# A change to a kernel

A Trainium2 kernel in raw Bass. Each change is traced through the code before it is run; then its result is given, and at the end why.

## The inputs

From the reference program:

~~~python
kernel_name = 'mk_adj_resnorm_d1_adj_r2_491d62'
_drawn_inputs = setup_inputs
def setup_inputs(seed: int=0):
    np.random.seed(seed)
    _w = jnp.asarray
    def _rec_inputs():
        import jax
        import jax.numpy as jnp
        _gk = jax.random.key(seed)
        x = -1.394e-06 + 0.9999 * jax.random.normal(jax.random.fold_in(_gk, 1), (8192, 256), jnp.float32)
        _w = (1.0 + jnp.arange(8192, dtype=jnp.float32)) ** (-0.5)
        _w = _w / _w.mean()
        _pij = jnp.clip(0.000244141 * _w[:, None] * _w[None, :], 0.0, 1.0)
        _a = jax.random.uniform(jax.random.fold_in(_gk, 2), (8192, 8192)) < _pij
        adj = _a.astype(jnp.int32)
        return (x, adj)
    x, adj = _rec_inputs()
    def _L0_gnn_setup():
        import jax, jax.numpy as jnp
        import numpy as np
        N = 4096
        IN_F = 256
        OUT_F = 256
        ALPHA = 0.2
        NEG_BIG = -9000000000000000.0
        key = jax.random.key(seed)
        k1, k2, k3, k4 = jax.random.split(key, 4)
        adjacency = jax.random.randint(k1, (N, N), 0, 2, dtype=jnp.int32)
        features = jax.random.normal(k2, (N, IN_F), dtype=jnp.float32)
        W = jax.random.normal(k3, (IN_F, OUT_F), dtype=jnp.float32) * (1.0 / np.sqrt(IN_F))
        attn = jax.random.normal(k4, (2 * OUT_F, 1), dtype=jnp.float32) * 0.05
        return {'adjacency': adjacency, 'features': features, 'W': W, 'attn': attn}
    _L0_gnn_all = _L0_gnn_setup()
    _L0_gnn_in = {k: v for k, v in _L0_gnn_all.items() if k in ('W', 'attn')}
    del _L0_gnn_all
    return {'x': x, 'adj': adj, 'L0_gnn_W': _L0_gnn_in['W'], 'L0_gnn_attn': _L0_gnn_in['attn']}
def setup_inputs(seed=0):
    import zlib
    import numpy as np
    out = dict(_drawn_inputs(seed))
    spreads = {}
    factors = {}
    for name, (base, spread) in spreads.items():
        noise = np.random.default_rng([zlib.crc32(name.encode()), seed]).standard_normal(out[name].shape)
        drawn = base * np.exp(spread * noise) if base else spread * noise
        out[name] = jnp.asarray(drawn.astype(out[name].dtype))
    for name, factor in factors.items():
        out[name] = (out[name] * factor).astype(out[name].dtype)
    return out
~~~

## The kernel

This version passes the check below. Parts that the changes do not touch are left out, as marked.

~~~python
from contextlib import ExitStack
import math
import numpy as np
import concourse.bass as bass
from concourse import mybir
F32 = mybir.dt.float32
I32 = mybir.dt.int32
U32 = mybir.dt.uint32
BF16 = mybir.dt.bfloat16
ALU = mybir.AluOpType
ACT = mybir.ActivationFunctionType
AX_X = mybir.AxisListType.X
# ... lines 13 to 17 left out
K = 7
ON_PE = 4
BLOCKS = 16
PKS = 2
# ... lines 22 to 28 left out
def gat_resnorm(nc, x, adj, W, attn, out):
    N, D = x.shape
    T = N // P
    C = D // P
    DA = D + 2
    GROUP = 2
    G = T // GROUP
# ... lines 36 to 45 left out
    out_tiles = out.rearrange("(t p) d -> p t d", p=P)
    haug = nc.dram_tensor("haug", (N + 1, DA), F32).ap()
    s2_row = nc.dram_tensor("s2_row", (T, P), F32).ap()
    haug_groups = haug[0:N, :].rearrange("(g u p) d -> p g u d", p=P, u=GROUP)
    with ExitStack() as ctx:
# ... lines 51 to 60 left out
        def sem(name):
            return ctx.enter_context(nc.semaphore(name))
        X = sb("X", [P, T, D], F32)
# ... lines 64 to 66 left out
        GATH = sb("GATH", [P, RING, K * DA], F32)
# ... lines 68 to 70 left out
        diag = sb("diag", [P, 2, 4, P], F32)
        PART = sb("PART", [P, 2, GROUP, D], F32)
        Y = sb("Y", [P, 2, GROUP, D], F32)
# ... lines 74 to 85 left out
        gate = small(8)
# ... lines 87 to 97 left out
        stats = small(6 * GROUP).rearrange("p (u c) -> p u c", u=GROUP)
        mean_var = small(4 * GROUP).rearrange("p (b u c) -> p b u c", b=2, u=GROUP)
        veps = small(GROUP)
        rstd = small(2 * GROUP).rearrange("p (b u) -> p b u", b=2)
        eps = small(GROUP)
        last_degree = small(1)
        minus_half = small(GROUP)
        gath_flat = GATH[:].rearrange("p r f -> p (r f)")
        HBS = 8
        HB = [gath_flat[:, b * GROUP * DA:(b + 1) * GROUP * DA].rearrange("p (u d) -> p u d", u=GROUP)
              for b in range(HBS)]
        at = HBS * GROUP * DA
        XT = [gath_flat[:, at + b * GROUP * D:at + (b + 1) * GROUP * D] for b in range(2)]
        at += 2 * GROUP * D
        x_sum = gath_flat[:, at:at + GROUP * D].rearrange("p (u d) -> p u d", u=GROUP)
        at += GROUP * D
        W_T_flat = gath_flat[:, at:at + C * D]
        W_T = W_T_flat.rearrange("p (o k) -> p o k", o=C)
# ... lines 116 to 120 left out
        y_flat = Y[:].rearrange("p b u d -> p (b u d)")
# ... lines 122 to 127 left out
        TH = T // 2
# ... lines 129 to 142 left out
        probsT = [diag[:, b, :, :].rearrange("p a b -> p (a b)") for b in range(2)]
        d16_flat = D16[:].rearrange("p k q -> p (k q)")
        heavyT = d16_flat[0:T, 0:2 * P].bitcast(F32)
        before = d16_flat[:, 2 * P:4 * P].bitcast(F32)
# ... lines 147 to 176 left out
        MG = 6
# ... lines 178 to 203 left out
        xT_ps = [ps(f"xT_ps{b}", [P, GROUP * D]) for b in range(2)]
        acc = ps("acc", [P, 2, 512])
# ... lines 206 to 209 left out
        proj = [acc, spare]
# ... lines 211 to 239 left out
        scan_steps = sem("scan_steps")
        gathered = [sem(f"gathered{r}") for r in range(RING)]
        pool_gated = sem("pool_gated")
        logit_steps = sem("logit_steps")
        exp_ready = sem("exp_ready")
        weight_steps = sem("weight_steps")
        diag_ready = sem("diag_ready")
        part_steps = sem("part_steps")
        sum_ready = sem("sum_ready")
        agg_ready = sem("agg_ready")
        elu_ready = sem("elu_ready")
        y_steps = sem("y_steps")
# ... lines 252 to 257 stand in the diff
        first_marked = sem("first_marked")
        bits_steps = sem("bits_steps")
        mid_unpacked = sem("mid_unpacked")
        mid_adj_loaded = sem("mid_adj_loaded")
        mid_spread = sem("mid_spread")
        mid_penalty = sem("mid_penalty")
        mid_half_masked = sem("mid_half_masked")
        mid_masked = sem("mid_masked")
        mid_floored = sem("mid_floored")
        mid_max_steps = sem("mid_max_steps")
        mid_sloped = sem("mid_sloped")
        mid_logged = sem("mid_logged")
        mid_exped = sem("mid_exped")
# ... lines 271 to 335 left out
        def pair_step(j):
            return soft_step(GROUP * j + 1)
        LAST = pair_step(G - 1) + 4
        def softs_at(s):
            return [t for t in range(T) if soft_step(t) == s]
        def pairs_at(s):
            return [j for j in range(G) if pair_step(j) == s]
# ... lines 343 to 367 left out
        PARTS = K - ON_PE
# ... lines 369 to 389 left out
        def _(sp):
            def load_x(i):
                sp.dma_start(X[:, X_CUTS[i]:X_CUTS[i + 1], :], x_tiles[:, X_CUTS[i]:X_CUTS[i + 1], :])\
                    .then_inc(x_loaded[i], 16)
            def load_half(q):
                if q >= 4:
                    sp.wait_ge(counted, q - 3)
                half = (q % 2) * HW
                if q == HALVES - 1:
                    sp.dma_start(ADJ[:, q % 4, 0:QW], adj_tiles[:, T - 1, HW:HW + QW]).then_inc(adj_loaded[q % 4], 16)
                    sp.dma_start(ADJ[:, q % 4, QW:], adj_tiles[:, T - 1, HW + QW:]).then_inc(quarter_loaded, 16)
                    return
                sp.dma_start(ADJ[:, q % 4, :], adj_tiles[:, q // 2, half:half + HW]).then_inc(adj_loaded[q % 4], 16)
            def store(j):
                sp.wait_ge(normed, 2 * (j + 1))
                sp.dma_start(out_tiles[:, GROUP * j:GROUP * (j + 1), :], Y[:, j % 2, :, :])\
                    .then_inc(out_stored[j % 2], 16)
            sp.dma_start(Waug[:, :, 0:D], W.rearrange("(c p) d -> p c d", p=P)).then_inc(params_loaded, 16)
            sp.dma_start(a12_flat, attn.rearrange("(c p) one -> p (c one)", p=P),
                         allow_slow_non_contiguous=True).then_inc(params_loaded, 16)
            load_x(0)
            load_half(0)
            load_half(1)
            load_x(1)
            load_half(2)
            load_half(3)
            load_x(2)
            for q in range(4, HALVES):
                load_half(q)
# ... lines 419 to 429 stand in the diff
            pe.wait_ge(params_loaded, 32)
            pe.wait_ge(ident_ready, 1)
            for o in range(C):
                for k in range(C):
                    done = nc.tensor.transpose(xT_ps[0][:, (o * C + k) * P:(o * C + k + 1) * P],
                                               Waug[:, k, o * P:(o + 1) * P], ident[:])
            done.then_inc(wT_ready, 1)
            pe.wait_ge(wT_copied, 1)
            for k in range(C):
                for o in range(C):
                    done = nc.tensor.matmul(acc[:, 0, 2 * k:2 * k + 2], W_T[:, o, k * P:(k + 1) * P],
                                            a12[:, o, :], start=(o == 0), stop=(o == C - 1))
            done.then_inc(wa_ready, 1)
            pe.wait_ge(waug_ready, 2)
            def transposes(g):
                pe.wait_ge(x_loaded[x_chunk(GROUP * g)], 16)
                if g >= 2:
                    pe.wait_ge(xT_copied, g - 1)
                for u in range(GROUP):
                    for c in range(C):
                        at = (u * C + c) * P
                        done = nc.tensor.transpose(xT_ps[g % 2][:, at:at + P],
                                                   X[:, GROUP * g + u, c * P:(c + 1) * P], ident[:])
                done.then_inc(xT_ready, 1)
            def project(g):
# ... lines 455 to 457 left out
                for u in range(GROUP):
                    for c in range(C):
                        at = (u * C + c) * P
                        done = nc.tensor.matmul(proj[g % 2][:, u, 0:DA], XT[g % 2][:, at:at + P], Waug[:, c, :],
                                                start=(c == 0), stop=(c == C - 1))
                done.then_inc(h_ready, 1)
            def pack(q):
# ... lines 465 to 471 left out
                if half == 0 and s >= PKS:
                    pe.wait_ge(scan_steps, SCAN * (s - PKS) + PLACED)
                if q == 2 * PKS:
                    pe.wait_ge(bits_steps, 1)
                for k in range(BH):
                    if q == HALVES - 1 and k == BH // 2:
                        pe.wait_ge(counted, q + 1)
                    done = nc.tensor.matmul(pk[s % PKS][:], D16[:, k, :],
                                            A16[:, q % 2, k * BW:(k + 1) * BW],
                                            start=(half == 0 and k == 0), stop=(half == 1 and k == BH - 1))
                done.then_inc(packed, 1)
            def slots(t):
# ... lines 484 to 492 stand in the diff
            transposes(0)
            transposes(1)
            for g in range(G):
                project(g)
                if g + 2 < G:
                    transposes(g + 2)
                for q in range(2 * EARLY):
                    if PACK_AFTER[q] == g:
                        pack(q)
            pe.wait_ge(x_summed, G)
            pe.wait_ge(xT_copied, G)
            for c in range(C):
                for u in range(GROUP):
                    done = nc.tensor.matmul(xT_ps[1][:, c:c + 1], x_sum[:, u, c * P:(c + 1) * P], ones,
                                            start=(u == 0), stop=(u == GROUP - 1))
            done.then_inc(mean_x_ready, 1)
            pe.wait_ge(mean_x_copied, 1)
            for c in range(C):
                done = nc.tensor.matmul(xT_ps[1][0:1, 0:D], mean_x[:, c:c + 1], Waug[:, c, 0:D],
                                        start=(c == 0), stop=(c == C - 1))
            done.then_inc(mean_h_ready, 1)
            pe.wait_ge(h_copied, 2 * G)
            nc.tensor.transpose(xT_ps[0][0:T, 0:P], S12[:, :, 1], ident[:]).then_inc(s2_turned, 1)
            def mid_spread_s2(x):
# ... lines 517 to 525 left out
                for t in range(MW // P):
                    row = c * (MW // P) + t
                    done = nc.tensor.matmul(xT_ps[t // 4][:, (t % 4) * P:(t % 4 + 1) * P],
                                            ident[0:T, row:row + 1].broadcast_to([T, P]), s2T,
                                            start=True, stop=True)
                done.then_inc(mid_spread, 1)
            def mid_turn(x):
# ... lines 533 to 537 left out
                for b in range(2):
                    for u in range(4):
                        at = (b * 4 + u) * P
                        done = nc.tensor.transpose(xT_ps[b][:, u * P:(u + 1) * P], mid_probs[:, at:at + P], ident[:])
                    done.then_inc(mid_turned, 1)
            def mid_sums(x):
# ... lines 544 to 548 left out
                for u in range(MW // P):
                    done = nc.tensor.matmul(mid_acc[:], mid_probsT[u // 4][:, (u % 4) * P:(u % 4 + 1) * P],
                                            X[:, c * (MW // P) + u, :], start=(u == 0), stop=(u == MW // P - 1))
                done.then_inc(mid_summed, 1)
            def mid_turn_agg(r):
# ... lines 554 to 556 left out
                for c in range(C):
                    done = nc.tensor.transpose(xT_ps[0][:, c * P:(c + 1) * P], mid_sum[:, c * P:(c + 1) * P], ident[:])
                done.then_inc(mid_agg_turned, 1)
            def mid_project(r):
                pe.wait_ge(mid_agg_copied, r + 1)
                for c in range(C):
                    done = nc.tensor.matmul(mid_acc[:], mid_aggT[:, c * P:(c + 1) * P], Waug[:, c, 0:D],
                                            start=(c == 0), stop=(c == C - 1))
                done.then_inc(mid_h_ready, 1)
# ... lines 566 to 574 left out
            def mid_list(k):
                pe.wait_ge(mid_marked, k + 1)
                for t in range(MG):
                    done = nc.tensor.matmul(list_ps[:, 2 * P:2 * P + 3], mid_marks[:, t, :], mid_ids[:, k * MG + t, :],
                                            start=(k == 0 and t == 0), stop=(k == MT // MG - 1 and t == MG - 1))
                done.then_inc(mid_listed, 1)
# ... lines 581 to 603 left out
            def list_rows(g, half):
                marks = marks_first if known(g) else marks_later
                pe.wait_ge(onehot_ready, 2 * g + half + 1)
                for t in range(TH):
                    done = nc.tensor.matmul(pk[0][:, 0:3], marks[:, t, :], row_ids[:, half * TH + t, :],
                                            start=(half == 0 and t == 0), stop=(half == 1 and t == TH - 1))
                done.then_inc(onehot_used, 1)
# ... lines 611 to 626 left out
            def dense_round(g, more):
                for n in range(NB + 1):
# ... lines 629 to 631 left out
                    if n < NB:
# ... lines 633 to 636 left out
                        for u in range(TB):
                            at = (n * TB + u) * P
                            done = nc.tensor.transpose(xT_ps[n % 2][:, u * P:(u + 1) * P], probs[:, at:at + P],
                                                       ident[:])
                        done.then_inc(probsT_ready, 1)
                    if n >= 1:
# ... lines 643 to 646 left out
                        for u in range(TB):
                            done = nc.tensor.matmul(acc[:, 0, 0:D], probsT[m % 2][:, u * P:(u + 1) * P],
                                                    X[:, m * TB + u, :], start=(m == 0 and u == 0),
                                                    stop=(m == NB - 1 and u == TB - 1))
                        done.then_inc(dense_sum, 1)
                pe.wait_ge(dense_steps, 9 * g + 3)
                for c in range(C):
                    done = nc.tensor.transpose(xT_ps[0][:, c * P:(c + 1) * P], rows_sum[:, c * P:(c + 1) * P],
                                               ident[:])
                done.then_inc(agg_turned, 1)
                pe.wait_ge(dense_steps, 9 * g + 4)
                for c in range(C):
                    done = nc.tensor.matmul(acc[:, 1, 0:D], aggT[:, c * P:(c + 1) * P], Waug[:, c, 0:D],
                                            start=(c == 0), stop=(c == C - 1))
                done.then_inc(h_sum_ready, 1)
            rounds(pe, heavy_rows(pe), rank_rows, dense_round)
        @block.vector
        def _(dve):
# ... lines 665 to 670 left out
            for k in range(BH):
                dve.tensor_scalar(D16[:, k, :], ident[:], 2.0 ** -k, None, ALU.mult).then_inc(d16_ready, 1)
# ... lines 673 to 675 left out
            for k in range(C):
                dve.tensor_copy(Waug[:, k, D:DA], acc[:, 0, 2 * k:2 * k + 2]).then_inc(waug_ready, 1)
# ... lines 678 to 682 left out
            def copy_h(g):
# ... lines 684 to 686 left out
                dve.tensor_copy(S12[:, GROUP * g:GROUP * (g + 1), :], proj[g % 2][:, :, D:DA]).then_inc(h_copied, 1)
                dve.tensor_copy(HB[g % HBS], proj[g % 2][:, :, 0:DA]).then_inc(h_copied, 1)
            def scan_max(s):
# ... lines 690 to 692 left out
                dve.memset(gate[:, 0:1], 0.0)
# ... lines 694 to 696 left out
            def mark_first(q):
# ... lines 698 to 700 left out
                if q == 1:
                    dve.wait_ge(first_marked, 2)
                    dve.tensor_scalar(degree[:, 0, 1:2], degree[:, 0, 1:2], HALF_SCALE, None, ALU.mult)\
                        .then_inc(first_degree, 1)
            def keep_bits():
                dve.tensor_scalar(first_words, pk[0][:], 2.0 ** (BLOCKS - 1), None, ALU.mult).then_inc(bits_steps, 1)
# ... lines 707 to 720 left out
            def scan_places(s):
                dve.wait_ge(scan_steps, SCAN * s + MAXED)
                dve.memset(gate[:, 1:2], 0.0)
                dve.max_index(places, vals[:, 0:FOUND], pk[s % PKS][:]).then_inc(scan_steps, 1)
            def scan_ids(s):
# ... lines 726 to 729 left out
                dve.tensor_tensor(vals[:, FOUND:], vals[:, 0:FOUND], lead.bitcast(F32), ALU.subtract)\
# ... lines 731 to 735 left out
                dve.scalar_tensor_tensor(out=score.rearrange("p (a b) -> p a b", a=2),
                                         in0=expo.rearrange("p (a b) -> p a b", a=2), scalar=float(BW),
                                         in1=places.unsqueeze(1).broadcast_to([P, 2, FOUND]),
                                         op0=ALU.mult, op1=ALU.subtract).then_inc(scan_steps, 1)
                dve.wait_ge(scan_steps, SCAN * s + 6)
                dve.memset(gate[:, 6:7], 0.0)
                dve.max(best, score).then_inc(scan_steps, 1)
                dve.wait_ge(scan_steps, SCAN * s + 7)
                dve.tensor_scalar(score[:, 0:FOUND], best, -1.0, float(BW * ZERO_BITS), ALU.mult, ALU.add)\
# ... lines 745 to 747 left out
                dve.tensor_scalar(pens[:, r, 1:K], best[:, 1:K], NO_EDGE, NEG_BIG, ALU.is_le, ALU.mult)\
# ... lines 749 to 751 left out
            def soft_logits(t):
# ... lines 753 to 759 left out
                dve.scalar_tensor_tensor(out=lz, in0=z, scalar=SLOPE, in1=z, op0=ALU.mult,
# ... lines 761 to 766 left out
            def soft_weights(t):
# ... lines 768 to 771 left out
                dve.tensor_scalar(weight, expd[:, b, :], rden[:, 0:1], None, ALU.mult).then_inc(weight_steps, 1)
                dve.wait_ge(weight_steps, WEIGHTS * t + 2)
                if t >= 2:
                    dve.wait_ge(sum_ready, t - 1)
                dve.tensor_tensor(diag[:, b, 0:ON_PE, :], ident[:].unsqueeze(1).broadcast_to([P, ON_PE, P]),
                                  weight[:, 0:ON_PE].unsqueeze(2).broadcast_to([P, ON_PE, P]), ALU.mult)\
                    .then_inc(diag_ready, 1)
                part = PART[:, j % 2, b, :]
                for k in range(ON_PE, K):
                    rows = GATH[:, r, k * DA:k * DA + D]
                    if k == ON_PE:
                        dve.tensor_scalar(part, rows, weight[:, k:k + 1], None, ALU.mult).then_inc(part_steps, 1)
                    else:
                        dve.wait_ge(part_steps, PARTS * t + k - ON_PE)
                        dve.scalar_tensor_tensor(out=part, in0=rows, scalar=weight[:, k:k + 1], in1=part,
                                                 op0=ALU.mult, op1=ALU.add).then_inc(part_steps, 1)
            def aggregate(j):
                dve.wait_ge(sum_ready, 2 * j + 2)
                dve.wait_ge(part_steps, PARTS * (2 * j + 2))
                dve.tensor_tensor(PART[:, j % 2, :, :], acc[:, j % 2, :].rearrange("p (u d) -> p u d", u=GROUP),
                                  PART[:, j % 2, :, :], ALU.add).then_inc(agg_ready, 1)
            def residual(j):
                b = j % 2
                dve.wait_ge(elu_ready, j + 1)
                dve.scalar_tensor_tensor(out=Y[:, b, :, :], in0=Y[:, b, :, :], scalar=1.0,
                                         in1=X[:, GROUP * j:GROUP * (j + 1), :], op0=ALU.min, op1=ALU.add)\
                    .then_inc(y_steps, 1)
                dve.wait_ge(y_steps, 4 * j + 1)
                dve.scalar_tensor_tensor(out=Y[:, b, :, :], in0=PART[:, b, :, :], scalar=0.0, in1=Y[:, b, :, :],
                                         op0=ALU.max, op1=ALU.add).then_inc(y_steps, 1)
                dve.wait_ge(y_steps, 4 * j + 2)
                for u in range(GROUP):
                    dve.bn_stats(stats[:, u, :], Y[:, b, u, :]).then_inc(y_steps, 1)
                dve.wait_ge(y_steps, 4 * j + 4)
                if j >= 2:
                    dve.wait_ge(rstd_ready, 2 * (j - 1))
                    dve.wait_ge(normed, 2 * (j - 1))
                dve.memset(gate[:, 2:3], 0.0)
                for u in range(GROUP):
                    dve.bn_aggr(mean_var[:, b, u, :], stats[:, u, :]).then_inc(var_ready, 1)
            def normalise(j):
                b = j % 2
                dve.wait_ge(rstd_ready, 2 * (j + 1))
# ... lines 815 to 820 stand in the diff
            for g in range(G):
                copy_h(g)
                if g + 2 < G:
                    copy_xT(g + 2)
                if g in (2, 4):
                    mark_first(g // 2 - 1)
                for s in range(EARLY):
                    if PACK_AFTER[2 * s + 1] == g:
                        pieces += [(scan_max, s), (scan_places, s), (scan_ids, s)]
                if pieces and g + 1 < G:
                    piece, s = pieces.pop(0)
                    piece(s)
            dve.wait_ge(mean_x_ready, 1)
            dve.tensor_scalar(mean_x, xT_ps[1][:, 0:C], 1.0 / N, None, ALU.mult).then_inc(mean_x_copied, 1)
# ... lines 835 to 845 left out
            def mid_mask(x):
# ... lines 847 to 850 left out
                if c == 0:
                    dve.tensor_scalar(mid_s1_slope, s1, SLOPE, None, ALU.mult).then_inc(mid_s1_ready, 1)
                dve.wait_ge(mid_penalty, x + 1)
                dve.wait_ge(mid_spread, x + 1)
                dve.memset(gate[:, 7:8], 0.0)
                for b in range(2):
                    half = mid_logit[:, b * MW // 2:(b + 1) * MW // 2]
                    done = dve.tensor_tensor_reduce(half, xT_ps[b][:], half, 1.0, -3.0e38, ALU.subtract, ALU.max,
                                                    mid_max[:, b:b + 1])
                    done.then_inc(mid_half_masked if b == 0 else mid_masked, 1)
# ... lines 861 to 871 left out
                dve.scalar_tensor_tensor(out=mid_m[:, x % 2:x % 2 + 1], in0=mid_z, scalar=SLOPE, in1=mid_z,
                                         op0=ALU.mult, op1=ALU.max).then_inc(mid_max_steps, 1)
# ... lines 874 to 877 left out
                dve.tensor_scalar(mid_negm, mid_m[:, x % 2:x % 2 + 1], -1.0, None, ALU.mult).then_inc(mid_max_steps, 1)
                before = x % 2 if c == 0 else (x + 1) % 2
                dve.tensor_tensor(mid_drop, mid_m[:, before:before + 1], mid_m[:, x % 2:x % 2 + 1], ALU.subtract)\
# ... lines 881 to 886 left out
            def mid_add(x):
# ... lines 888 to 896 left out
                else:
                    dve.wait_ge(mid_added, x)
                    dve.wait_ge(mid_den_steps, x)
                    dve.scalar_tensor_tensor(out=mid_sum, in0=mid_sum, scalar=mid_scale[:, b:b + 1], in1=mid_acc[:],
                                             op0=ALU.mult, op1=ALU.add).then_inc(mid_added, 1)
                    dve.scalar_tensor_tensor(out=mid_total, in0=mid_total, scalar=mid_scale[:, b:b + 1],
                                             in1=mid_den[:, b:b + 1], op0=ALU.mult, op1=ALU.add)\
                        .then_inc(mid_den_steps, 1)
            def mid_divide(r):
# ... lines 906 to 911 left out
                dve.tensor_scalar(mid_sum, mid_sum, mid_rden, None, ALU.mult).then_inc(mid_agg_steps, 1)
# ... lines 913 to 918 left out
            def mid_residual(r):
                rows = X[:, 0, :] if r == 0 else mid_y
# ... lines 921 to 924 left out
                dve.scalar_tensor_tensor(out=mid_y, in0=mid_sum, scalar=0.0, in1=rows, op0=ALU.max, op1=ALU.add)\
# ... lines 926 to 930 left out
                dve.bn_stats(mid_stats, mid_y).then_inc(mid_y_steps, 1)
                dve.wait_ge(mid_y_steps, 4 * r + 3)
                dve.memset(gate[:, 4:5], 0.0)
                dve.bn_aggr(mid_mv, mid_stats).then_inc(mid_y_steps, 1)
            def mid_normalise(r):
                dve.wait_ge(mid_rstd_steps, 2 * (r + 1))
                dve.tensor_scalar(mid_y, mid_y, mid_mv[:, 0:1], mid_rstd[:, 0:1], ALU.subtract, ALU.mult)\
                    .then_inc(mid_normed, 1)
            def mid_note():
# ... lines 940 to 945 left out
                dve.scalar_tensor_tensor(out=handled[:, here], in0=degree[:, here, 1], scalar=1.0 / HALF_SCALE,
                                         in1=degree[:, here, 0], op0=ALU.mult, op1=ALU.add).then_inc(mid_noted, 1)
# ... lines 948 to 955 left out
            def mid_rank_rows():
                dve.wait_ge(mid_ranked, 1)
                dve.scalar_tensor_tensor(out=mid_rank, in0=list_ps[:, P:P + T], scalar=1.0, in1=handled,
                                         op0=ALU.add, op1=ALU.mult).then_inc(mid_rank_steps, 1)
# ... lines 960 to 962 left out
                dve.scalar_tensor_tensor(out=handled, in0=mid_rank, scalar=P - 0.5, in1=handled, op0=ALU.is_le,
                                         op1=ALU.mult).then_inc(mid_rank_steps, 1)
                dve.wait_ge(mid_rank_steps, 3)
                dve.wait_ge(first_degree, 1)
                dve.scalar_tensor_tensor(out=handled[:, 0:1], in0=degree[:, 0:1, 1], scalar=1.0 / HALF_SCALE,
                                         in1=degree[:, 0:1, 0], op0=ALU.mult, op1=ALU.add).then_inc(mid_rank_steps, 1)
# ... lines 969 to 972 left out
                dve.tensor_scalar(mid_z, handled[:, 0:1], -float(N), float(N), ALU.mult, ALU.add)\
# ... lines 974 to 984 left out
            def mid_finish_list():
# ... lines 986 to 988 left out
                dve.scalar_tensor_tensor(out=list_id[:, 0:1], in0=listed[:, 0:1], scalar=float(P),
                                         in1=listed[:, 1:2], op0=ALU.mult, op1=ALU.add).then_inc(mid_list_steps, 1)
                dve.wait_ge(mid_list_steps, 2)
                dve.scalar_tensor_tensor(out=list_id[:, 1:2], in0=listed[:, 2:3], scalar=-float(N),
                                         in1=list_id[:, 0:1], op0=ALU.mult, op1=ALU.add).then_inc(mid_list_steps, 1)
# ... lines 994 to 996 left out
                dve.tensor_scalar(mid_next[:, 2:3], list_id[:, 1:2], float(DA // 2), float(DA // 2 * (N + 1) - 1),
                                  ALU.mult, ALU.add).then_inc(mid_list_steps, 1)
                for c in range(MC):
                    dve.tensor_scalar(mid_parts[:, c:c + 1], list_id[:, 1:2], float(MC), float(MC * N + c),
                                      ALU.mult, ALU.add).then_inc(mid_list_steps, 1)
# ... lines 1002 to 1031 left out
            def before_scan(s):
                for j in pairs_at(s - 4):
                    normalise(j)
                for t in softs_at(s - 1):
                    soft_weights(t)
            def after_scan(s):
                for t in softs_at(s):
                    soft_logits(t)
                for j in pairs_at(s - 2):
                    residual(j)
                for j in pairs_at(s - 1):
                    aggregate(j)
# ... lines 1044 to 1055 left out
            dve.scalar_tensor_tensor(out=rank, in0=degree[:, :, 1], scalar=1.0 / HALF_SCALE, in1=degree[:, :, 0],
                                     op0=ALU.mult, op1=ALU.add).then_inc(degrees_summed, 1)
# ... lines 1058 to 1060 left out
            dve.tensor_tensor(heavy[:], heavy[:], handled, ALU.subtract).then_inc(heavy_noted, 1)
            dve.wait_ge(heavy_noted, 1)
            dve.tensor_reduce(heavy_in_row, heavy[:], AX_X, ALU.add).then_inc(heavy_noted, 1)
            soft_logits(T - 3)
            mid_copy_agg(1)
            dve.wait_ge(heavy_total, 1)
            dve.tensor_copy(n_heavy[0:1, :], list_ps[0:1, 3 * P:3 * P + 1]).then_inc(heavy_counted, 1)
            residual(G - 3)
            soft_weights(T - 3)
            mid_copy_h(1)
            soft_logits(T - 2)
            soft_weights(T - 2)
            aggregate(G - 2)
            mid_residual(1)
# ... lines 1075 to 1086 stand in the diff
                dve.wait_ge(ranks_ready, 1)
                dve.scalar_tensor_tensor(out=rank, in0=list_ps[:, P:P + T], scalar=1.0, in1=heavy[:], op0=ALU.add,
                                         op1=ALU.mult).then_inc(rank_steps, 1)
                dve.wait_ge(rank_steps, 1)
                dve.tensor_scalar(rank, rank, -1.0, None, ALU.add).then_inc(rank_ready, 1)
            L = 4 + CH
            def mark_ranks(g, half):
                marks = marks_first if known(g) else marks_later
                if half == 0:
                    dve.wait_ge(rank_ready, g + 1)
                    if known(g):
                        dve.wait_ge(dense_consts, 7)
# ... lines 1099 to 1103 left out
            def finish_list(g):
# ... lines 1105 to 1111 left out
                dve.scalar_tensor_tensor(out=list_id[:, 0:1], in0=listed[:, 0:1], scalar=float(P),
                                         in1=listed[:, 1:2], op0=ALU.mult, op1=ALU.add).then_inc(list_steps, 1)
                dve.wait_ge(list_steps, L * g + 2)
                dve.scalar_tensor_tensor(out=list_id[:, 1:2], in0=listed[:, 2:3], scalar=-float(N),
                                         in1=list_id[:, 0:1], op0=ALU.mult, op1=ALU.add).then_inc(list_steps, 1)
                dve.wait_ge(list_steps, L * g + 3)
                dve.tensor_scalar(next_rows, list_id[:, 1:2], float(N), None, ALU.add).then_inc(list_steps, 1)
                for c in range(CH):
                    dve.tensor_scalar(next_parts[:, c:c + 1], list_id[:, 1:2], float(CH), float(CH * N + c),
                                      ALU.mult, ALU.add).then_inc(list_steps, 1)
            def mask_columns(g, chunks):
                for c in chunks:
                    cols = slice(c * CW, (c + 1) * CW)
                    dve.wait_ge(adj_gathered[c], 16 * g + 16)
                    dve.tensor_scalar(logit[:, cols], rows_adj[:, cols], 0.0, NEG_BIG / SLOPE, ALU.is_le, ALU.mult)\
                        .then_inc(pen_ready, 1)
                    dve.wait_ge(pen_ready, CH * g + c + 1)
                    dve.memset(gate[:, 3:4], 0.0)
                    dve.tensor_tensor_reduce(logit[:, cols], logit[:, cols], s2_all[:, cols], 1.0, -3.0e38,
                                             ALU.add, ALU.max, chunk_max[:, c:c + 1]).then_inc(masked_ready, 1)
            def row_maxima(g):
# ... lines 1133 to 1138 left out
                dve.scalar_tensor_tensor(out=lz[:, 0:1], in0=z[:, 0:1], scalar=SLOPE, in1=z[:, 0:1],
                                         op0=ALU.mult, op1=ALU.max).then_inc(dense_max, 1)
                dve.wait_ge(dense_max, 4 * g + 3)
                dve.tensor_scalar(neg_max[:, 0:1], lz[:, 0:1], -1.0, None, ALU.mult).then_inc(dense_max, 1)
            def make_logits(g, chunks):
                for c in chunks:
# ... lines 1145 to 1147 left out
                    dve.tensor_scalar(slope_z, logit[:, cols], rows_h[:, D:D + 1], SLOPE, ALU.add, ALU.mult)\
# ... lines 1149 to 1152 left out
            def dense_round(g, more):
# ... lines 1154 to 1170 left out
                dve.tensor_scalar(rows_sum, acc[:, 0, 0:D], rden[:, 0:1], None, ALU.mult).then_inc(dense_steps, 1)
                dve.wait_ge(dense_steps, 9 * g + 3)
                dve.memset(gate[:, 4:5], 0.0).then_inc(sum_taken, 1)
# ... lines 1174 to 1179 left out
                dve.tensor_copy(rows_sum, acc[:, 1, 0:D]).then_inc(dense_steps, 1)
                dve.wait_ge(dense_steps, 9 * g + 5)
                dve.wait_ge(x_gathered, 16 * g + 16)
                dve.scalar_tensor_tensor(out=rows_y, in0=rows_sum, scalar=0.0, in1=rows_x, op0=ALU.max,
                                         op1=ALU.add).then_inc(dense_steps, 1)
                with more():
                    make_logits(g + 1, [1])
                dve.wait_ge(dense_steps, 9 * g + 6)
                dve.wait_ge(dense_exp, g + 1)
                dve.scalar_tensor_tensor(out=rows_y, in0=rows_e, scalar=1.0, in1=rows_y, op0=ALU.min,
                                         op1=ALU.add).then_inc(dense_steps, 1)
                dve.wait_ge(dense_steps, 9 * g + 7)
                dve.bn_stats(stats[:, 0, :], rows_y).then_inc(dense_steps, 1)
# ... lines 1193 to 1199 stand in the diff
                mark_ranks(0, 0)
                mark_ranks(0, 1)
                finish_list(0)
                dve.wait_ge(s2_loaded, 16)
                mask_columns(0, range(CH))
                row_maxima(0)
                make_logits(0, [0])
                make_logits(0, [1])
            rounds(dve, heavy_rows(dve), first, dense_round)
        @block.scalar
        def _(act):
            def count(q):
# ... lines 1212 to 1224 left out
            def soft_exp(t):
# ... lines 1226 to 1229 left out
                act.activation(expd[:, b, :], logits[:, b, :], ACT.Exp, bias=neg_max[:, b:b + 1],
                               accum_out=den[:, b:b + 1]).then_inc(exp_ready, 1)
            def elu_exp(j):
                b = j % 2
                act.wait_ge(agg_ready, j + 1)
                if j < 2:
                    act.wait_ge(extras_stored, 32)
                    act.wait_ge(mean_h_ready, 1)
                else:
                    act.wait_ge(out_stored[b], 16 * (j // 2))
                act.activation(Y[:, b, :, :], PART[:, b, :, :], ACT.Exp).then_inc(elu_ready, 1)
# ... lines 1241 to 1254 left out
            def mid_exp(x):
# ... lines 1256 to 1263 left out
                act.activation(mid_probs, mid_logit, ACT.Exp, bias=mid_negm, accum_out=mid_den[:, b:b + 1])\
                    .then_inc(mid_exped, 1)
                act.activation(mid_scale[:, b:b + 1], mid_drop, ACT.Exp).then_inc(mid_scaled, 1)
# ... lines 1267 to 1270 left out
            def mid_elu_exp(r):
                act.wait_ge(mid_h_copied, r + 1)
                act.activation(mid_e, mid_sum, ACT.Exp).then_inc(mid_elu, 1)
# ... lines 1274 to 1288 left out
                count(q)
            for s in range(EARLY, T):
                count(2 * s)
                for x in chunk_at(s - 2):
                    mid_penalise(x)
                count(2 * s + 1)
                for t in softs_at(s - 1):
                    soft_exp(t)
                for j in pairs_at(s - 2):
                    elu_exp(j)
                mid_pieces(s)
            soft_exp(T - 3)
            mid_elu_exp(1)
# ... lines 1302 to 1308 stand in the diff
                act.wait_ge(logits_ready, CH * g + c + 1)
                act.activation(probs[:, cols], logit[:, cols], ACT.Exp, bias=neg_max[:, 0:1],
                               accum_out=chunk_den[:, c:c + 1]).then_inc(probs_ready, 1)
            def dense_round(g, more):
                for n in range(NB):
                    act.wait_ge(probsT_ready, NB * g + n + 1)
                    if n >= 2:
                        act.wait_ge(dense_sum, NB * g + n - 1)
                    act.activation(probsT[n % 2], xT_ps[n % 2][:], ACT.Copy).then_inc(probsT_copied, 1)
                    if n in (0, 3, 5):
                        exps(g, (0, 3, 5).index(n) + 1)
                with more():
# ... lines 1321 to 1323 left out
                act.activation(rows_e, rows_sum, ACT.Exp).then_inc(dense_exp, 1)
            rounds(act, heavy_rows(act), lambda: exps(0, 0), dense_round)
        @block.gpsimd
        def _(pool):
# ... lines 1328 to 1332 left out
            pool.memset(minus_half, -0.5).then_inc(consts_ready, 1)
            pool.memset(eps, EPS).then_inc(consts_ready, 1)
# ... lines 1335 to 1351 left out
            def sum_x(g):
                pool.wait_ge(x_loaded[x_chunk(GROUP * g)], 16)
                if g >= 1:
                    pool.wait_ge(x_summed, g)
                pool.tensor_tensor(x_sum, x_sum, X[:, GROUP * g:GROUP * (g + 1), :], ALU.add).then_inc(x_summed, 1)
# ... lines 1357 to 1359 left out
            for g in range(G):
                for m in range(min(3 * g // 2, G), min(3 * (g + 1) // 2, G)):
# ... lines 1362 to 1368 left out
            for b in range(HBS):
                pool.wait_ge(h_stored[b], 16 * (G // HBS))
            pool.wait_ge(extras_stored, 32)
            def gather(t):
                r = t % RING
                pool.wait_ge(scan_steps, SCAN * t + IDS_READY)
                if t >= RING:
                    pool.wait_ge(sum_ready, t - RING + 1)
                    pool.wait_ge(part_steps, PARTS * (t - RING + 1))
                if t >= 1:
                    pool.wait_ge(pool_gated, t)
                pool.tensor_tensor(pool_gate, minus_half[:, 0:1], minus_half[:, 0:1], ALU.add)\
# ... lines 1381 to 1386 left out
            def inverse_std(j):
                b = j % 2
                pool.wait_ge(var_ready, 2 * (j + 1))
                if j >= 1:
                    pool.wait_ge(rstd_ready, 2 * j)
                if j >= 2:
                    pool.wait_ge(normed, 2 * (j - 1))
                pool.tensor_tensor(veps, mean_var[:, b, :, 1], eps, ALU.add).then_inc(rstd_ready, 1)
                pool.wait_ge(rstd_ready, 2 * j + 1)
                pool.tensor_tensor(rstd[:, b, :], veps, minus_half, ALU.pow).then_inc(rstd_ready, 1)
# ... lines 1397 to 1410 left out
            def mid_gate():
# ... lines 1412 to 1414 left out
                pool.tensor_tensor(pool_gates[:, 5:6], minus_half[:, 0:1], minus_half[:, 0:1], ALU.add)\
# ... lines 1416 to 1436 left out
            def mid_inverse_std(r):
# ... lines 1438 to 1440 left out
                pool.tensor_tensor(mid_rstd[:, 1:2], mid_mv[:, 1:2], eps[:, 0:1], ALU.add).then_inc(mid_rstd_steps, 1)
                pool.wait_ge(mid_rstd_steps, 2 * r + 1)
                pool.tensor_tensor(mid_rstd[:, 0:1], mid_rstd[:, 1:2], minus_half[:, 0:1], ALU.pow)\
                    .then_inc(mid_rstd_steps, 1)
            def mid_store(r):
                pool.wait_ge(mid_normed, r + 1)
                if r == 0:
                    pool.wait_ge(out_stored[0], 16)
                else:
                    for b in range(2):
                        pool.wait_ge(out_stored[b], 16 * (MID_TILES // 2 // 2 + 1))
# ... lines 1452 to 1468 left out
            for t in range(T):
                gather(t)
                mid_pieces(t)
                for j in range(G):
                    if std_after(j) == t:
                        inverse_std(j)
            def prepare(g):
                rows = bass.IndirectOffsetOnAxis(ap=next_rows, axis=0)
# ... lines 1477 to 1480 left out
                pool.tensor_tensor(pool_gates[:, at:at + 1], minus_half[:, 0:1], minus_half[:, 0:1], ALU.add)
# ... lines 1482 to 1487 left out
                if known(g):
                    pool.wait_ge(sum_ready, T - 2)
                    pool.wait_ge(part_steps, PARTS * (T - 2))
                pool.indirect_dma_start(out=rows_h, out_offset=None, in_=haug, in_offset=rows,
                                        bounds_check=N - 1, oob_is_err=False).then_inc(rows_gathered, 16)
            def dense_round(g, more):
                rows = bass.IndirectOffsetOnAxis(ap=round_rows, axis=0)
                pool.wait_ge(list_steps, (4 + CH) * (g + 1))
                pool.tensor_tensor(pool_gates[:, 2:3], minus_half[:, 0:1], minus_half[:, 0:1], ALU.add)
                pool.tensor_copy(round_rows, next_rows).then_inc(round_taken, 1)
                pool.wait_ge(round_taken, g + 1)
                pool.tensor_tensor(pool_gates[:, 4:5], minus_half[:, 0:1], minus_half[:, 0:1], ALU.add)
                pool.indirect_dma_start(out=rows_x, out_offset=None, in_=x, in_offset=rows,
# ... lines 1501 to 1504 left out
                pool.tensor_tensor(veps[:, 0:1], mean_var[:, 0, 0, 1:2], eps[:, 0:1], ALU.add).then_inc(dense_norm, 1)
                pool.wait_ge(dense_norm, 4 * g + 1)
                pool.tensor_tensor(rstd[:, 0, 0:1], veps[:, 0:1], minus_half[:, 0:1], ALU.pow).then_inc(dense_norm, 1)
                pool.tensor_tensor(rows_y, rows_y, mean_var[:, 0, 0, 0:1].broadcast_to([P, D]), ALU.subtract)\
                    .then_inc(dense_norm, 1)
                pool.wait_ge(dense_norm, 4 * g + 3)
                pool.tensor_tensor(rows_y, rows_y, rstd[:, 0, 0:1].broadcast_to([P, D]), ALU.mult)\
                    .then_inc(dense_norm, 1)
                pool.wait_ge(dense_norm, 4 * g + 4)
                pool.tensor_tensor(pool_gates[:, 3:4], minus_half[:, 0:1], minus_half[:, 0:1], ALU.add)
                pool.indirect_dma_start(out=out, out_offset=rows, in_=rows_y, in_offset=None,
                                        bounds_check=N - 1, oob_is_err=False).then_inc(rows_stored, 16)
                pool.wait_ge(rows_stored, 16 * g + 16)
                pool.tensor_tensor(veps[:, 0:1], minus_half[:, 0:1], minus_half[:, 0:1], ALU.add)\
                    .then_inc(round_open, 1)
# ... lines 1520 to 1529 stand in the diff
                pool.wait_ge(mid_stored, 32)
                pool.dma_start(s2_all, s2_row.rearrange("t p -> (t p)").partition_broadcast(P)).then_inc(s2_loaded, 16)
                prepare(0)
            rounds(pool, heavy_rows(pool), first, dense_round)
_INS = ['x', 'adj', 'L0_gnn_W', 'L0_gnn_attn']
def kernel(**inputs):
    import concourse.bacc as _bacc
    from concourse import mybir as _mybir
    from concourse.bass_utils import run_bass_kernel_spmd as _run
    nc = _bacc.Bacc("TRN2", target_bir_lowering=False, num_devices=1)
    arrays, args = {}, []
    for name in _INS:
# ... lines 1542 to 1550 left out
~~~

## The check

Each version is built for the chip and then run in the instruction-level simulator with its race detector on. The run must end, and the outputs must be finite and agree with the reference within bounds. A version can fail by a data race, a semaphore race, a deadlock, NaN or inf, wrong values, a read of memory that it has not written, or a refusal by the build. The simulator fills memory that was never written with NaN and refuses most reads of bytes that still belong to an earlier tile.

## Change 1, to the kernel above

~~~diff
--- before.py
+++ after.py
@@ -252,6 +252,11 @@
         var_ready = sem("var_ready")
         rstd_ready = sem("rstd_ready")
         normed = sem("normed")
+        last_agg = sem("last_agg")
+        last_elu = sem("last_elu")
+        last_y = sem("last_y")
+        last_var = sem("last_var")
+        last_rstd = sem("last_rstd")
         out_stored = [sem(f"out_stored{b}") for b in range(2)]
         mid_consts = sem("mid_consts")
         first_degree = sem("first_degree")
@@ -419,11 +424,14 @@
                 for j in range(G):
                     if 2 * (pair_step(j) + 4) + 4 == q:
                         store(j)
-            for j in range(G):
+            for j in range(G - 1):
                 if 2 * (pair_step(j) + 4) + 4 >= HALVES:
                     store(j)
-            for b in range(2):
-                sp.wait_ge(out_stored[b], 16 * (G // 2))
+            for u in range(GROUP):
+                sp.wait_ge(normed, 2 * (G - 1) + u + 1)
+                sp.dma_start(out_tiles[:, T - 2 + u, :], Y[:, 1, u, :]).then_inc(out_stored[1], 16)
+            sp.wait_ge(out_stored[0], 16 * (G // 2))
+            sp.wait_ge(out_stored[1], 16 * (G // 2) + 16)
             sp.wait_ge(mid_stored, 32)
         @block.tensor
         def _(pe):
@@ -484,9 +492,10 @@
                 j = t // 2
                 pe.wait_ge(diag_ready, t + 1)
                 if j >= 2:
-                    pe.wait_ge(agg_ready, j - 1)
+                    pe.wait_ge(agg_ready, G - 1 if t == T - 1 else j - 1)
+                into = acc[:, 0, 0:D] if t == T - 1 else acc[:, j % 2, (t % 2) * D:(t % 2 + 1) * D]
                 for k in range(ON_PE):
-                    done = nc.tensor.matmul(acc[:, j % 2, (t % 2) * D:(t % 2 + 1) * D], diag[:, t % 2, k, :],
+                    done = nc.tensor.matmul(into, diag[:, t % 2, k, :],
                                             GATH[:, t % RING, k * DA:k * DA + D],
                                             start=(k == 0), stop=(k == ON_PE - 1))
                 done.then_inc(sum_ready, 1)
@@ -815,6 +824,32 @@
                 for u in range(GROUP):
                     dve.tensor_scalar(Y[:, b, u, :], Y[:, b, u, :], mean_var[:, b, u, 0:1], rstd[:, b, u:u + 1],
                                       ALU.subtract, ALU.mult).then_inc(normed, 1)
+            def last_aggregate(u):
+                t = T - 2 + u
+                dve.wait_ge(sum_ready, t + 1)
+                dve.wait_ge(part_steps, PARTS * (t + 1))
+                dve.tensor_tensor(PART[:, 1, u, :], acc[:, 1 - u, 0:D], PART[:, 1, u, :], ALU.add)\
+                    .then_inc(last_agg, 1)
+            def last_residual(u):
+                rows = Y[:, 1, u, :]
+                dve.wait_ge(last_elu, u + 1)
+                dve.scalar_tensor_tensor(out=rows, in0=rows, scalar=1.0, in1=X[:, T - 2 + u, :], op0=ALU.min,
+                                         op1=ALU.add).then_inc(last_y, 1)
+                dve.wait_ge(last_y, 3 * u + 1)
+                dve.scalar_tensor_tensor(out=rows, in0=PART[:, 1, u, :], scalar=0.0, in1=rows, op0=ALU.max,
+                                         op1=ALU.add).then_inc(last_y, 1)
+                dve.wait_ge(last_y, 3 * u + 2)
+                dve.wait_ge(var_ready, 2 * (G - 1))
+                dve.bn_stats(stats[:, u, :], rows).then_inc(last_y, 1)
+                dve.wait_ge(last_y, 3 * u + 3)
+                dve.wait_ge(rstd_ready, 2 * (G - 2))
+                dve.wait_ge(normed, 2 * (G - 2))
+                dve.memset(gate[:, 2:3], 0.0)
+                dve.bn_aggr(mean_var[:, 1, u, :], stats[:, u, :]).then_inc(last_var, 1)
+            def last_normalise(u):
+                dve.wait_ge(last_rstd, 2 * (u + 1))
+                dve.tensor_scalar(Y[:, 1, u, :], Y[:, 1, u, :], mean_var[:, 1, u, 0:1], rstd[:, 1, u:u + 1],
+                                  ALU.subtract, ALU.mult).then_inc(normed, 1)
             copy_xT(0)
             copy_xT(1)
             pieces = []
@@ -1075,12 +1110,15 @@
             normalise(G - 3)
             soft_logits(T - 1)
             soft_weights(T - 1)
+            last_aggregate(0)
             residual(G - 2)
-            aggregate(G - 1)
+            last_residual(0)
+            last_aggregate(1)
             mid_normalise(1)
             normalise(G - 2)
-            residual(G - 1)
-            normalise(G - 1)
+            last_residual(1)
+            last_normalise(0)
+            last_normalise(1)
             def rank_rows():
                 dve.wait_ge(turned, 1)
                 dve.tensor_copy(heavyT, list_ps[0:T, 0:P]).then_inc(turned_copied, 1)
@@ -1193,7 +1231,8 @@
                 dve.wait_ge(dense_steps, 9 * g + 8)
                 dve.memset(gate[:, 5:6], 0.0)
                 dve.bn_aggr(mean_var[:, 0, 0, :], stats[:, 0, :]).then_inc(dense_steps, 1)
-            dve.wait_ge(agg_ready, G)
+            dve.wait_ge(agg_ready, G - 1)
+            dve.wait_ge(last_agg, GROUP)
             dve.memset(gate[:, 4:5], 0.0).then_inc(sum_taken, 1)
             def first():
                 rank_rows()
@@ -1302,7 +1341,10 @@
             soft_exp(T - 2)
             elu_exp(G - 2)
             soft_exp(T - 1)
-            elu_exp(G - 1)
+            act.wait_ge(out_stored[1], 16 * (G // 2 - 1))
+            for u in range(GROUP):
+                act.wait_ge(last_agg, u + 1)
+                act.activation(Y[:, 1, u, :], PART[:, 1, u, :], ACT.Exp).then_inc(last_elu, 1)
             def exps(g, c):
                 cols = slice(c * CW, (c + 1) * CW)
                 act.wait_ge(dense_max, 4 * g + 4)
@@ -1520,10 +1562,17 @@
             mid_inverse_std(1)
             inverse_std(G - 2)
             mid_store(1)
-            inverse_std(G - 1)
+            pool.wait_ge(rstd_ready, 2 * (G - 1))
+            pool.wait_ge(normed, 2 * (G - 2))
+            for u in range(GROUP):
+                pool.wait_ge(last_var, u + 1)
+                pool.tensor_tensor(veps[:, u:u + 1], mean_var[:, 1, u, 1:2], eps[:, 0:1], ALU.add).then_inc(last_rstd, 1)
+                pool.wait_ge(last_rstd, 2 * u + 1)
+                pool.tensor_tensor(rstd[:, 1, u:u + 1], veps[:, u:u + 1], minus_half[:, 0:1], ALU.pow)\
+                    .then_inc(last_rstd, 1)
             def first():
-                for b in range(2):
-                    pool.wait_ge(out_stored[b], 16 * (G // 2))
+                pool.wait_ge(out_stored[0], 16 * (G // 2))
+                pool.wait_ge(out_stored[1], 16 * (G // 2) + 16)
                 pool.tensor_tensor(veps[:, 0:1], minus_half[:, 0:1], minus_half[:, 0:1], ALU.add)\
                     .then_inc(round_open, 1)
                 dense_constants()
~~~

### Trace

1. The hunks in the diff's order:
- Five new semaphores: `last_agg`, `last_elu`, `last_y`, `last_var`, `last_rstd`.
- SP: the pair loop stops at `G - 1`. Two one-tile stores of `Y[:, 1, u, :]` on `out_stored[1]`; final waits become 16·(G//2) and 16·(G//2)+16.
- PE `slots`: t = T−1 goes to `acc[:, 0, 0:D]` behind `agg_ready` G−1.
- DVE: new `last_aggregate`, `last_residual`, `last_normalise` on `PART[:, 1]`, `Y[:, 1]`, `stats`, `mean_var[:, 1]`.
- DVE tail: the last pair's calls are replaced and interleaved.
- DVE gate before `sum_taken`: `agg_ready` G−1 plus `last_agg` GROUP.
- ACT: `elu_exp(G - 1)` becomes two activations.
- Pool: `inverse_std(G - 1)` becomes two column-wise steps; `first` waits with the new counts.

2. Sizes. N = 8192 gives T = 64 and G = 32; GROUP = 2, D = 256, K = 7, ON_PE = 4, PARTS = 3. The last pair is j = 31, with tiles 62 and 63 and b = 1. The new semaphores add five to a total whose declarations are partly left out. The Trainium skill's overview gives the 256 on the core, of which some are reserved; the total cannot be formed.

3. PSUM. `acc` is [P, 2, 512] of fp32, so each middle index is one 2 KiB bank. Tile 62 keeps `acc[:, 1, 0:256]`, bank 1. Tile 63 now takes bank 0, columns 0..255, which pair 30 (tiles 60, 61) used. Can it overwrite pair 30 before DVE has read it? The new wait is `agg_ready` 31, and `aggregate(30)` raises the 31st count after reading bank 0. That closes it.

4. Do the readers match the new places? `acc[:, 1 - u, 0:D]` gives bank 1 for u = 0 and bank 0 for u = 1. `last_aggregate(0)` may read bank 1 while PE writes tile 63 into bank 0. The PSUM page of the Trainium skill makes a collision a matter of bank × quadrant, and these are different banks. `last_aggregate(0)` waits `sum_ready` 63 and `last_aggregate(1)` waits 64, so each bank is finished when read. `start=(k == 0)` clears bits in bank 0 only, where no group is open.

5. Can the stronger PE wait close a cycle? `slots(63)` already waits `diag_ready` 64, raised by `soft_weights(63)`, which follows `aggregate(G - 2)` in the DVE queue. So count 31 is needed anyway, and no new dependency arises.

6. PART. `soft_weights(62)` leaves `part_steps` at 189 and `soft_weights(63)` at 192. `last_aggregate` waits 3·63 = 189 and 3·64 = 192, so every in-place sum is complete. It writes `PART[:, 1, u, :]`, and ACT reads that after `last_agg` u+1. In `last_residual`, the second read of PART follows `last_elu` u+1, itself after `last_agg`. The one-PSUM-input rule holds: one operand is `acc`, the other is SBUF.

7. Y. Before ACT writes `Y[:, 1, u, :]`, pair 29's store must be done. Odd pairs 1..29 make 15 stores, 240; ACT waits 16·(16−1) = 240. Could a later store supply part of that count? The two final stores wait `normed` 63 and 64, which depend on these very activations. Only the first 15 can meet it.

8. `last_y`. Three increments per u: u = 0 waits 1, 2, 3 and u = 1 waits 4, 5, 6. Each wait sits between the writer and the next reader of `rows` or `stats`, so the same-engine stale-read hazard in the VectorE page of the Trainium skill is covered. `stats[:, u, :]` was read by pair 30's `bn_aggr`; `var_ready` 62 is its second count, 2·31. No printed line needs the removed `y_steps` 125..128.

9. `mean_var[:, 1]` was last used by pair 29: by Pool up to `rstd_ready` 60, by `normalise(29)` up to `normed` 60. The waits `2 * (G - 2)` equal 60 each, so the overwrite is ordered. Shapes: `mean_var[:, 1, u, :]` is [P, 2], as `bn_aggr` had it before.

10. Pool. `veps` was read by pair 30's power step; `rstd_ready` 62 covers that. `rstd[:, 1]` was read by `normalise(29)`; `normed` 60 covers that. `last_rstd` goes 1, 2, 3, 4. The u = 1 wait for 3 needs all three increments issued so far. DVE's wait for 2 at u = 0 asks for the first power. Could the u = 1 add count in its place? Each Q7 core takes Pool instructions in order, and an instruction completes only when all eight cores have finished, so the second add cannot complete before the first power. `eps[:, 0:1]` and `minus_half[:, 0:1]` are columns filled at the start.

11. Deadlock over the tail. DVE runs `last_aggregate(0)`, `residual(30)`, `last_residual(0)`, `last_aggregate(1)`, `mid_normalise(1)`, `normalise(30)`, `last_residual(1)`, then both normalisations.
- `residual(30)` needs `elu_ready` 31; ACT's `elu_exp(30)` precedes `soft_exp(63)`, already passed.
- `last_residual(0)` needs `last_elu` 1; ACT needs store 29, whose `normed` 60 came from `normalise(G - 3)` earlier.
- Pool's `inverse_std(30)` has `var_ready` 62 from `residual(30)`, so `normalise(30)` passes.
- `mid_store(1)` needs `mid_normed` 2, raised before `normalise(30)`.
- `last_residual(1)` needs `last_elu` 2, from ACT after `last_aggregate(1)`.
- `last_normalise(0)` needs Pool past `mid_store(1)`, which waits only for earlier counts.

No cycle.

12. Stores. `normalise(30)` brings `normed` to 62; the last two bring 63 and 64, matching `2 * (G - 1) + u + 1`. The store of tile 62 may run while DVE writes tile 63's half of Y; the bytes are disjoint. `out_stored[1]` ends at 15·16 + 32 = 272 = 16·16 + 16. Two DMAs share it in flight, and the DMA page warns against that where a partial count is awaited. Both remaining waits ask for the full 272, so they close. `out_stored[0]` ends at 256 with pairs 0..30.

13. Was pair 31 also issued in the first SP loop? `pair_step(31)` follows tile 63, the condition exceeds HALVES = 128, and the old second loop handled it. It is now issued once, as two tiles.

14. Later users. DVE raises `sum_taken` after `last_agg` 2, so both banks have been read. Pool's `first` starts dense work after 256 and 272, hence after all uses of Y. Lines around the dense rounds are left out; a hidden wait on old totals such as `elu_ready` G cannot be checked, and no printed line has one.

15. Weighing: every changed count agrees and each reuse has an ordering wait. The riskiest access is tile 63's matmul into bank 0, closed by `pe.wait_ge(agg_ready, G - 1 if t == T - 1 else j - 1)`. The arithmetic is unchanged, only split by tile. The forecast is a pass, with the residual risk in unseen waits.

Verdict before the run: it passes the check (chance of passing: 89 in 100).

### Result

The version passed the check.

## Why change 1 passed

A near version failed with a data race:

~~~text
PsumBankConflict: PSUM bank conflict (core 0): DVE READ(acc) and the earlier PE WRITE(acc) both use PSUM bank 3, partitions 0-31, and nothing orders them: the earlier instruction is PE instruction #1971 and engine DVE is only synchronized with PE instructions through #1967.
Prior Instruction I-2947 :  PE Matmult out=[dt.float32@acc_set+768:[[1024, 128], [1, 256]]] in=[dt.float32@GATH_set+6192:[[7224, 128], [1, 256]], dt.float32@diag_set+896:[[1024, 128], [1, 128]]] start_tensor_calc=False stop_tensor_calc=True tile_size=(128, 128) tile_position=(0, 0)  update:S[sum_ready]++1
[cut]
~~~

From that version to this one:

~~~diff
--- before.py
+++ after.py
@@ -493,7 +493,8 @@
                 pe.wait_ge(diag_ready, t + 1)
                 if j >= 2:
-                    pe.wait_ge(agg_ready, j - 1)
+                    pe.wait_ge(agg_ready, G - 1 if t == T - 1 else j - 1)
+                into = acc[:, 0, 0:D] if t == T - 1 else acc[:, j % 2, (t % 2) * D:(t % 2 + 1) * D]
                 for k in range(ON_PE):
-                    done = nc.tensor.matmul(acc[:, j % 2, (t % 2) * D:(t % 2 + 1) * D], diag[:, t % 2, k, :],
+                    done = nc.tensor.matmul(into, diag[:, t % 2, k, :],
                                             GATH[:, t % RING, k * DA:k * DA + D],
                                             start=(k == 0), stop=(k == ON_PE - 1))
@@ -828,5 +829,5 @@
                 dve.wait_ge(sum_ready, t + 1)
                 dve.wait_ge(part_steps, PARTS * (t + 1))
-                dve.tensor_tensor(PART[:, 1, u, :], acc[:, 1, u * D:(u + 1) * D], PART[:, 1, u, :], ALU.add)\
+                dve.tensor_tensor(PART[:, 1, u, :], acc[:, 1 - u, 0:D], PART[:, 1, u, :], ALU.add)\
                     .then_inc(last_agg, 1)
             def last_residual(u):
~~~

The easiest place to break was PSUM: `last_aggregate(0)` needs only tile 62, so it may read while PE is still summing tile 63. `into = acc[:, 0, 0:D] if t == T - 1 ...` puts tile 63 in the other bank, and `acc[:, 1 - u, 0:D]` reads bank 1 for u = 0 and bank 0 for u = 1. Each index of `acc` spans 512 fp32, one bank. Bank 0 held pair 30, and `agg_ready` at `G - 1`, 31, holds PE until `aggregate(30)` has read it.

The near version kept tile 63 at `acc_set+768`, columns 256..511 of bank 1, while `last_aggregate` read `acc[:, 1, u * D:(u + 1) * D]`. Its message sets a DVE read against PE #1971 with synchronization through #1967. The gap of four equals the ON_PE matmuls of tile 63, so #1967 is likely tile 62's last and the reader likely `last_aggregate(0)`. The columns differ but the bank does not. The deciding rule is in the message and in the PSUM page of the Trainium skill: two engines on one bank × quadrant must be ordered, whatever the addresses.

On a chip. No chip run of this version is shown, and a pass in the simulator leaves that open.

The trace in hindsight. The forecast was right. Steps 3 and 4 decided it: the bank 0 reuse behind `agg_ready` 31, and the separate banks for the early read. Recounted: `part_steps` 189 and 192, `normed` 62 to 64, `out_stored[1]` 240 and then 272, `last_rstd` 1 to 4. Step 11's "waits only for earlier counts" for `mid_store(1)` rested on the value of `MID_TILES`, which is left out. Step 13 rested on `soft_step`, also left out, and step 14 on unseen dense lines. In the simulator the run settles these for the paths it took: it ended without a deadlock or a missing store, and no hidden wait on an old total held it there. Whether the dense rounds ran on these inputs is not shown.

To carry over. To be checked when a per-pair PSUM read is split so that the first half is read before the second is summed, and nothing orders that read against the second's matmuls: that the two halves lie in different banks or quadrants, and that the bank borrowed for the second waits for its earlier reader.
